# A change to a kernel

A Trainium2 kernel in Tile for eight cores. Each change is traced through the code before it is run; then its result is given, and at the end why.

## The inputs

From the reference program:

~~~python
kernel_name = 'mk_adj_ffn_d1_adj_r2_41131b'
~~~

The reference program's inputs, by name, type and shape, before any split over the cores:

~~~text
x: bfloat16 [1354, 256]
adj: bfloat16 [1354, 1354]
L0_gnn_W_sa: bfloat16 [256, 256]
L0_gnn_a_sa: bfloat16 [1, 512]
L0_gnn_W_gcnb: bfloat16 [256, 256]
L0_gnn_b_gcnb: bfloat16 [256]
L0_gnn_Wa: bfloat16 [1, 512]
L0_gnn_ba: bfloat16 [1]
L0_gnn_Wb: bfloat16 [1, 512]
L0_gnn_bb: bfloat16 [1]
L0_ffn_gate_w: bfloat16 [256, 16]
L0_ffn_routing_bias: bfloat16 [16]
L0_ffn_w1: bfloat16 [16, 256, 1365]
L0_ffn_w2: bfloat16 [16, 256, 1365]
L0_ffn_w3: bfloat16 [16, 1365, 256]
L0_ffn_sw1: bfloat16 [256, 1365]
L0_ffn_sw2: bfloat16 [256, 1365]
L0_ffn_sw3: bfloat16 [1365, 256]
~~~

## The kernel

This version passes the check below. Parts that the changes do not touch are left out, as marked.

~~~python
import concourse.bass as bass
from concourse import mybir
from concourse.masks import make_identity
BF = mybir.dt.bfloat16
F32 = mybir.dt.float32
ALU = mybir.AluOpType
ACT = mybir.ActivationFunctionType
AX = mybir.AxisListType
N, D, H, E = 1354, 256, 1365, 16
NT, LAST = 11, 74
OWN, HALF = 170, 85
HT = [128] * 10 + [85]
S, HS, NP, BIG, DUM = 256, 128, 5, 16384.0, 1360
TAB = DUM + S
FL = 340
PL = 256 + 16 + 4
U32, I32 = mybir.dt.uint32, mybir.dt.int32
ET = mybir.EngineType
def input_shard_spec():
    return {}
def kernel(tc, ins, outs):
    nc = tc.nc
    out = outs[0]
    x, adj = ins["x"], ins["adj"]
    with tc.sbuf_pool(name="const", bufs=1) as cp, \
         tc.sbuf_pool(name="work", bufs=2) as wp, \
         tc.sbuf_pool(name="wts", bufs=1) as wt:
        xa = cp.tile([128, NT, D], BF, name="xa")
        nc.sync.dma_start(out=xa[:, 0:4, :], in_=x[0:512, :].rearrange("(k p) d -> p k d", p=128))
        arow = cp.tile([4, 128], BF, name="arow")
# ... lines 31 to 35 left out
        xo = cp.tile([HALF, 2, D], BF, name="xo")
        nc.scalar.dma_start(out=xo[:], in_=x[bass.ds(start, OWN), :].rearrange("(h p) d -> p h d", p=HALF))
        wsa = cp.tile([128, 2, D], BF, name="wsa")
        nc.scalar.dma_start(out=wsa[:], in_=ins["L0_gnn_W_sa"].rearrange("(k p) d -> p k d", p=128))
        ao = cp.tile([HALF, 2, N], BF, name="ao")
        nc.scalar.dma_start(out=ao[:], in_=adj[bass.ds(start, OWN), :].rearrange("(h p) d -> p h d", p=HALF))
        prow = cp.tile([8, 128], BF, name="prow")
        for i, nm in enumerate(("L0_gnn_Wa", "L0_gnn_Wb")):
            nc.sync.dma_start(out=prow[4 * i:4 * i + 4, :], in_=ins[nm].rearrange("o (k p) -> (o k) p", p=128))
        wgc = cp.tile([128, 2, D], BF, name="wgc")
        nc.sync.dma_start(out=wgc[:], in_=ins["L0_gnn_W_gcnb"].rearrange("(k p) d -> p k d", p=128))
        bgc = cp.tile([HALF, D], BF, name="bgc")
        nc.sync.dma_start(out=bgc[:], in_=ins["L0_gnn_b_gcnb"].rearrange("(o d) -> o d", o=1).to_broadcast([HALF, D]))
        bab = cp.tile([HALF, 2], BF, name="bab")
        nc.sync.dma_start(out=bab[:, 0:1], in_=ins["L0_gnn_ba"].rearrange("(o d) -> o d", o=1).to_broadcast([HALF, 1]))
        nc.sync.dma_start(out=bab[:, 1:2], in_=ins["L0_gnn_bb"].rearrange("(o d) -> o d", o=1).to_broadcast([HALF, 1]))
        gw = cp.tile([128, 2, E], BF, name="gw")
        nc.sync.dma_start(out=gw[:], in_=ins["L0_ffn_gate_w"].rearrange("(k p) e -> p k e", p=128))
        rb = cp.tile([HALF, E], BF, name="rb")
        nc.sync.dma_start(out=rb[:], in_=ins["L0_ffn_routing_bias"].rearrange("(o d) -> o d", o=1).to_broadcast([HALF, E]))
        ident = cp.tile([128, 128], BF, name="ident")
        make_identity(nc, ident[:])
        ident32 = cp.tile([128, 128], F32, name="ident32")
        mhalf = cp.tile([128, 13], F32, name="mhalf")
        nc.vector.memset(mhalf[:], -0.5)
        ones = cp.tile([128, 128], BF, name="ones")
        nc.vector.memset(ones[:], 1.0)
        wz = cp.tile([128, 512], BF, name="wz")
        nc.vector.memset(wz[:], 0.0)
        st = cp.tile([128, 13, 6], F32, name="st")
        nc.vector.memset(st[:], 1.0)
        W = []
        for j in range(4):
            W.append((wt.tile([128, 2, H], BF, name=f"w1_{j}"), wt.tile([128, 2, H], BF, name=f"w2_{j}"), wt.tile([128, 11, D], BF, name=f"w3_{j}")))
        W += W[0:2]
        def load_expert(j, e, behind=None):
            w1, w2, w3 = W[j]
            if e is None:
                s1, s2_, s3 = ins["L0_ffn_sw1"], ins["L0_ffn_sw2"], ins["L0_ffn_sw3"]
            else:
                s1, s2_, s3 = (ins["L0_ffn_w%d" % i][bass.ds(e, 1)].rearrange("o a b -> (o a) b") for i in (1, 2, 3))
            ds = [nc.sync.dma_start(out=w1[:], in_=s1.rearrange("(k p) h -> p k h", p=128)),
# ... lines 78 to 80 left out
            if behind is not None:
                for d, b in zip(ds[:3], [behind] + ds):
                    tc.add_manual_dep(d.ins, b.ins.name, mybir.DependencyInfo(mybir.DependencyClass.Sync, mybir.DependencyReason.DATA), reason="rows first")
# ... lines 84 to 88 left out
        with gp as gp, man0:
            rows = [128] * 10 + [LAST]
            idle = gp.tile([128, 512], F32, name="idle")
            def warm(n):
                for _ in range(n):
                    nc.tensor.matmul(idle[:], lhsT=ones[:], rhs=wz[:], start=True, stop=True)
            rr = cp.tile([128, 13], F32, name="rr")
            nbs = cp.tile([128, 13], F32, name="nbs")
            def norm_a(st, rr, lo, hi, p=128):
                n = hi - lo
                dd = wp.tile([128, 13], F32, tag="ln_d")
                vv = wp.tile([128, 13], F32, tag="ln_v")
                nc.vector.tensor_tensor(out=dd[:p, :n], in0=st[:p, lo:hi, 1], in1=st[:p, lo:hi, 4], op=ALU.subtract)
                nc.vector.tensor_tensor(out=vv[:p, :n], in0=st[:p, lo:hi, 2], in1=st[:p, lo:hi, 5], op=ALU.add)
                nc.vector.scalar_tensor_tensor(out=dd[:p, :n], in0=dd[:p, :n], scalar=64.0, in1=dd[:p, :n], op0=ALU.mult, op1=ALU.mult)
                nc.vector.tensor_tensor(out=vv[:p, :n], in0=vv[:p, :n], in1=dd[:p, :n], op=ALU.add)
                nc.vector.tensor_scalar(out=vv[:p, :n], in0=vv[:p, :n], scalar1=1.0 / D, scalar2=1e-5, op0=ALU.mult, op1=ALU.add)
                nc.gpsimd.tensor_tensor(out=rr[:p, lo:hi], in0=vv[:p, :n], in1=mhalf[:p, :n], op=ALU.pow)
                nc.vector.tensor_tensor(out=sms[:p, lo:hi], in0=st[:p, lo:hi, 1], in1=st[:p, lo:hi, 4], op=ALU.add)
            sms = cp.tile([128, 13], F32, name="sms")
            def norm_b(st, rr, nbs, lo, hi, p=128):
                nc.vector.scalar_tensor_tensor(out=nbs[:p, lo:hi], in0=sms[:p, lo:hi], scalar=-0.5, in1=rr[:p, lo:hi], op0=ALU.mult, op1=ALU.mult)
            def normalize(eng, out, src, k, r, rr=rr, nbs=nbs):
                if eng is nc.scalar:
                    nc.scalar.activation(out=out, in_=src, func=ACT.Identity, scale=rr[:r, k:k + 1], bias=nbs[:r, k:k + 1])
                else:
                    eng.tensor_scalar(out=out, in0=src, scalar1=rr[:r, k:k + 1], scalar2=nbs[:r, k:k + 1], op0=ALU.mult, op1=ALU.add)
            xn = cp.tile([128, NT, D], BF, name="xn")
            xno = cp.tile([HALF, 2, D], BF, name="xno")
            pv = gp.tile([128, 512], F32, name="pv")
            nc.vector.memset(pv[:, 0:32], 0.0)
            psr = pv[:, 16:32]
            pm = pv[:HALF, 64:128]
            xT0 = cp.tile([128, 2 * NT, 128], BF, name="xT0")
            def flip_x(g):
                pt = gp.tile([128, 8, 128], BF, tag="tr", bufs=3)
                n = 8 if g < 2 else 6
                for i in range(n):
                    k, q = divmod(8 * g + i, 2)
                    nc.tensor.transpose(pt[:, i, :rows[k]], xa[:rows[k], k, q * 128:(q + 1) * 128], ident[:rows[k], :rows[k]])
                nf = n if g < 2 else 4
                nc.scalar.copy(out=xT0[:, 8 * g:8 * g + nf, :], in_=pt[:, :nf, :])
                if g == 2:
                    nc.scalar.copy(out=xT0[:, 20:22, :LAST], in_=pt[:, 4:6, :LAST])
            aT = cp.tile([128, NT, OWN], BF, name="aT")
            def flip_a(ks, copy):
                pt = gp.tile([128, 5, 2, 86], BF, tag="tr", bufs=3)
                n, r = len(ks), rows[ks[0]]
                for k in ks:
                    for h in range(2):
                        nc.tensor.transpose(pt[:r, k - ks[0], h, :HALF], ao[:, h, k * 128:k * 128 + r], ident[:HALF, :HALF])
                copy(out=aT[:r, ks[0]:ks[0] + n, :].rearrange("p k (h i) -> p k h i", h=2), in_=pt[:r, :n, :, :HALF])
            sr = cp.tile([128, NT], F32, name="sr")
            s99 = cp.tile([128, NT], F32, name="s99")
            s01 = cp.tile([128, NT], F32, name="s01")
            def s_right(lo, hi):
                nc.vector.tensor_tensor(out=sr[:, lo:hi], in0=psr[:, lo:hi], in1=rr[:, 2 + lo:2 + hi], op=ALU.mult)
                nc.vector.scalar_tensor_tensor(out=sr[:, lo:hi], in0=nbs[:, 2 + lo:2 + hi], scalar=vs[:], in1=sr[:, lo:hi], op0=ALU.mult, op1=ALU.add)
                nc.vector.tensor_scalar(out=s99[:, lo:hi], in0=sr[:, lo:hi], scalar1=0.99, scalar2=None, op0=ALU.mult)
                nc.vector.tensor_scalar(out=s01[:, lo:hi], in0=sr[:, lo:hi], scalar1=-0.01, scalar2=None, op0=ALU.mult)
            def xv(lo, hi):
                for k in range(lo, hi):
                    for q in range(2):
                        nc.tensor.matmul(psr[:rows[k], k:k + 1], lhsT=xT0[:, 2 * k + q, :rows[k]], rhs=vb[:, q, 1:2], start=(q == 0), stop=(q == 1))
            un = cp.tile([128, NT, OWN], F32, name="un")
            ex = cp.tile([128, NT, OWN], BF, name="ex")
            eT = cp.tile([128, NT, OWN], BF, name="eT")
            nz = cp.tile([128, NT, OWN], BF, name="nz")
            def score(lo, hi):
                for k in range(lo, hi):
                    r = rows[k]
                    nc.vector.tensor_scalar(out=un[:r, k, :], in0=l99[:r], scalar1=s99[:r, k:k + 1], scalar2=0.0, op0=ALU.add, op1=ALU.max)
                    nc.scalar.activation(out=ex[:r, k, :], in_=un[:r, k, :], func=ACT.Exp, scale=-1.0, bias=s01[:r, k:k + 1])
            def edges(lo, hi):
                nc.vector.tensor_scalar(out=nz[:rows[lo], lo:hi, :], in0=aT[:rows[lo], lo:hi, :], scalar1=0.0, scalar2=None, op0=ALU.not_equal)
            def mask(lo, hi):
                r = rows[lo]
                nc.vector.tensor_tensor(out=eT[:r, lo:hi, :], in0=nz[:r, lo:hi, :], in1=ex[:r, lo:hi, :], op=ALU.mult)
            pag = gp.tile([128, 2, OWN], F32, name="pag")
            peg = gp.tile([128, 2, OWN], F32, name="peg")
            def agg(dst, mat, q, order, fill=0):
                for n, k in enumerate(order):
                    nc.tensor.matmul(dst[:, q, :], lhsT=xn[:rows[k], k, q * 128:(q + 1) * 128], rhs=mat[:rows[k], k, :], start=(n == 0), stop=(n == NT - 1))
                    if n < 7:
                        warm(fill)
            onesm = cp.tile([HALF, 128], BF, name="onesm")
            nc.vector.memset(onesm[:], 1.0)
            um = cp.tile([HALF, 128], BF, name="um")
            nc.vector.memset(um[:], 1.0)
            valid = cp.tile([HALF, 16], BF, name="valid")
            nc.vector.memset(valid[:], 1.0)
            offs = cp.tile([128, NP], F32, name="offs")
            nc.vector.memset(offs[:, 0:2], BIG)
            one16 = cp.tile([128, E], F32, name="one16")
            nc.vector.memset(one16[:], 1.0)
            mine = cp.tile([HALF, 2, PL], BF, name="mine")
            nc.vector.memset(mine[:, :, D + E + 2:PL], 1.0)
            M = cp.tile([HALF, 17, E], BF, name="M")
            nc.vector.memset(M[:, 16, :], 0.0)
            ohs = cp.tile([128, NP, E], F32, name="ohs")
            gio = cp.tile([128, 8, 3], F32, name="gio")
            nc.gpsimd.iota(gio[:], pattern=[[1, 8], [8, 3]], base=0, channel_multiplier=0, allow_small_or_imprecise_dtypes=True)
            eoh = cp.tile([128, 2, E], F32, name="eoh")
            nc.gpsimd.iota(eoh[:], pattern=[[-1, 2], [1, E]], base=0, channel_multiplier=0, allow_small_or_imprecise_dtypes=True)
            auf = cp.tile([HALF, 2, 2], F32, name="auf")
            nc.gpsimd.iota(auf[:, :, 0], pattern=[[1, 2]], base=0, channel_multiplier=0, allow_small_or_imprecise_dtypes=True)
            nc.gpsimd.iota(auf[:, :, 1], pattern=[[0, 2]], base=0, channel_multiplier=1, allow_small_or_imprecise_dtypes=True)
            iof = cp.tile([128, S], F32, name="iof")
            nc.gpsimd.iota(iof[:], pattern=[[1, S]], base=0, channel_multiplier=0, allow_small_or_imprecise_dtypes=True)
            nc.gpsimd.affine_select(out=um[:], in_=um[:], pattern=[[1, 128]], compare_op=ALU.is_gt, fill=0.0, base=0, channel_multiplier=-1)
            vv = valid[:, 0:12].rearrange("p (r t) -> p r t", t=2)[:, :, 1]
            nc.gpsimd.affine_select(out=vv, in_=vv, pattern=[[0, 6]], compare_op=ALU.is_gt, fill=0.0, base=HALF - 1, channel_multiplier=-1)
            eio = cp.tile([128, E], F32, name="eio")
            nc.gpsimd.iota(eio[:], pattern=[[1, E]], base=0, channel_multiplier=0, allow_small_or_imprecise_dtypes=True)
            ndum = cp.tile([HS, 2], F32, name="ndum")
            nc.gpsimd.iota(ndum[:], pattern=[[-HS, 2]], base=-DUM, channel_multiplier=-1, allow_small_or_imprecise_dtypes=True)
            tab = nc.dram_tensor("tab", [TAB, PL], BF)
            acc = nc.dram_tensor("acc", [TAB, D], BF)
            zero = cp.tile([HALF, 4, PL], BF, name="zero")
            nc.gpsimd.memset(zero[:], 0.0)
            nc.vector.tensor_copy(out=ident32[:], in_=ident[:])
            g3 = cp.tile([128, 3], F32, name="g3")
            nc.vector.tensor_copy(out=g3[:], in_=gio[:, bass.ds(pid, 1), :].rearrange("p o j -> p (o j)"))
            c2 = cp.tile([128, 1], F32, name="c2")
# ... lines 213 to 215 left out
            iob = cp.tile([128, S], BF, name="iob")
            nc.vector.tensor_copy(out=iob[:], in_=iof[:])
            nc.vector.tensor_copy(out=mine[:, :, D + E:D + E + 2], in_=auf[:])
            def stats(lo, hi):
                for k in range(lo, hi):
                    nc.vector.bn_stats(out=st[:rows[k], 2 + k, :], in_=xa[:rows[k], k, :])
            warm(6)
            flip_x(0)
            stats(0, 4)
            for h in range(2):
                nc.vector.bn_stats(out=st[:HALF, h, :], in_=xo[:, h, :])
            norm_a(st, rr, 0, 2, HALF)
            cols = cp.tile([128, 3, 2, 2], BF, name="cols")
            pvb = gp.tile([128, 4], BF, tag="tr", bufs=3)
            nc.tensor.transpose(pvb[:], arow[:], ident[:4, :4])
            nc.scalar.copy(out=cols[:, 0].rearrange("p b c -> p (b c)"), in_=pvb[:])
            pw = gp.tile([128, 2, D], BF, tag="tr", bufs=3)
            for k in range(2):
                for q in range(2):
                    nc.tensor.transpose(pw[:, q, k * 128:(k + 1) * 128], wsa[:, k, q * 128:(q + 1) * 128], ident[:])
            wT = cp.tile([128, 2, D], BF, name="wT")
            nc.scalar.copy(out=wT[:], in_=pw[:])
            flip_x(1)
            flip_a(range(0, 5), nc.scalar.copy)
            stats(4, 6)
            norm_a(st, rr, 2, 8)
            for k in range(2):
                for q in range(2):
                    nc.tensor.matmul(pv[:, 2 * k:2 * k + 2], lhsT=wT[:, q, k * 128:(k + 1) * 128], rhs=cols[:, 0, :, q], start=(q == 0), stop=(q == 1))
            norm_b(st, rr, nbs, 0, 2, HALF)
            vb = cp.tile([128, 2, 2], BF, name="vb")
            nc.vector.tensor_copy(out=vb[:].rearrange("p k s -> p (k s)"), in_=pv[:, 0:4])
            for h in range(2):
                normalize(nc.vector, xno[:, h, :], xo[:, h, :], h, HALF)
            vlb = cp.tile([128, 2, 128], BF, name="vlb")
            nc.vector.tensor_copy(out=vlb[:], in_=vb[:, :, 0:1].to_broadcast([128, 2, 128]))
            flip_x(2)
            for k in range(2):
                nc.tensor.matmul(pv[:, 4:5], lhsT=ones[:], rhs=vb[:, k, 1:2], start=(k == 0), stop=(k == 1))
            xoT = cp.tile([128, 2, OWN], BF, name="xoT")
            pt = gp.tile([128, 2, 2, 86], BF, tag="tr", bufs=3)
            for k in range(2):
                for h in range(2):
                    nc.tensor.transpose(pt[:, k, h, :HALF], xno[:, h, k * 128:(k + 1) * 128], ident[:HALF, :HALF])
            nc.scalar.copy(out=xoT[:].rearrange("p k (h i) -> p k h i", h=2), in_=pt[:, :, :, :HALF])
            xv(0, NT)
            psl = gp.tile([128, OWN], F32, name="psl")
            for k in range(2):
                nc.tensor.matmul(psl[:], lhsT=vlb[:, k, :], rhs=xoT[:, k, :], start=(k == 0), stop=(k == 1))
            l99 = cp.tile([128, OWN], F32, name="l99")
            nc.scalar.activation(out=l99[:], in_=psl[:], func=ACT.Copy, scale=0.99)
            flip_a(range(5, 10), nc.scalar.copy)
            flip_a(range(10, 11), nc.scalar.copy)
            stats(6, 7)
            norm_b(st, rr, nbs, 2, 8)
            for k in range(0, 6):
                normalize(nc.gpsimd, xn[:, k, :], xa[:, k, :], 2 + k, 128)
            stats(7, 9)
            vs = cp.tile([128, 1], F32, name="vs")
            nc.vector.tensor_copy(out=vs[:], in_=pv[:, 4:5])
            s_right(0, 6)
            stats(9, NT)
            norm_a(st, rr, 8, 13)
            score(0, 3)
            edges(0, 5)
            score(3, 6)
            warm(4)
            for h in range(2):
                for k in range(2):
                    nc.tensor.matmul(pm[:, 12 + h:13 + h], lhsT=xoT[:, k, h * HALF:(h + 1) * HALF], rhs=vb[:, k, 0:1], start=(k == 0), stop=(k == 1))
            for k in range(2):
                nc.tensor.matmul(pv[:, 32:48], lhsT=ones[:], rhs=gw[:, k, :], start=(k == 0), stop=(k == 1))
            pvb = gp.tile([128, 8], BF, tag="tr", bufs=3)
            nc.tensor.transpose(pvb[:], prow[:], ident[:8, :8])
            nc.scalar.copy(out=cols[:, 1:3].rearrange("p a b c -> p (a b c)"), in_=pvb[:])
            norm_b(st, rr, nbs, 8, 13)
            s_right(6, NT)
            score(6, 8)
            mask(0, 5)
            score(8, NT)
            for k in range(6, NT):
                normalize(nc.gpsimd, xn[:rows[k], k, :], xa[:rows[k], k, :], 2 + k, rows[k])
            edges(5, 10)
            edges(10, 11)
            mask(5, 8)
            mask(8, 10)
            mask(10, 11)
            order = range(NT)
            agg(pag, aT, 0, order, 1)
            agg(pag, aT, 1, order)
            for q in range(4):
                nc.sync.dma_start(out=acc[q * 340:q * 340 + 340, :].rearrange("(s p) d -> p s d", p=HALF), in_=zero[:, :, 0:D])
            nc.sync.dma_start(out=acc[DUM:TAB, :].rearrange("(p k) d -> p k d", k=4), in_=zero[:64, 0:4, 0:D])
            nc.sync.dma_start(out=tab[DUM:TAB, :].rearrange("(p k) d -> p k d", k=4), in_=zero[:64, 0:4, :])
            gT = cp.tile([128, 2, OWN], BF, name="gT")
            nc.scalar.copy(out=gT[:], in_=pag[:])
            for h in range(2):
                hs = slice(h * HALF, (h + 1) * HALF)
                for k in range(4):
                    nc.tensor.matmul(pm[:, 2 * h:2 * h + 2], lhsT=(gT[:, k, hs] if k < 2 else xoT[:, k - 2, hs]), rhs=cols[:, 1:3].rearrange("p a b c -> p a (b c)")[:, :, k], start=(k == 0), stop=(k == 3))
            pb = gp.tile([HALF, 2, D], F32, tag="tr", bufs=3)
            for h in range(2):
                for k in range(2):
                    nc.tensor.matmul(pb[:, h, :], lhsT=gT[:, k, h * HALF:(h + 1) * HALF], rhs=wgc[:, k, :], start=(k == 0), stop=False)
                nc.tensor.matmul(pb[:, h, :], lhsT=ones[0:1, 0:HALF], rhs=bgc[0:1, :], start=False, stop=True)
            for h in range(2):
                for k in range(NT):
                    nc.tensor.matmul(pm[:, 8 + h:9 + h], lhsT=eT[:rows[k], k, h * HALF:(h + 1) * HALF], rhs=ones[:rows[k], 0:1], start=(k == 0), stop=(k == NT - 1))
            order = range(NT)
            agg(peg, eT, 0, order)
            g = cp.tile([HALF, 2, 2], F32, name="g")
            den = cp.tile([HALF, 2], F32, name="den")
            eps = cp.tile([HALF, 2], F32, name="eps")
            nc.scalar.activation(out=eps[:], in_=pm[:, 12:14], func=ACT.Exp, scale=0.01)
            nc.vector.tensor_tensor(out=g[:], in0=pm[:, 0:4].rearrange("p (h c) -> p h c", c=2), in1=bab[:].unsqueeze(1).to_broadcast([HALF, 2, 2]), op=ALU.add)
            nc.scalar.activation(out=g[:], in_=g[:], func=ACT.Tanh, scale=0.5)
            hT0 = cp.tile([128, 2, OWN], BF, name="hT0")
            nc.vector.tensor_copy(out=hT0[:, 0, :], in_=peg[:, 0, :])
            agg(peg, eT, 1, order)
            nc.vector.tensor_scalar(out=g[:], in0=g[:], scalar1=0.5, scalar2=0.5, op0=ALU.mult, op1=ALU.add)
            nc.vector.scalar_tensor_tensor(out=den[:], in0=eps[:], scalar=1e-5, in1=pm[:, 8:10], op0=ALU.mult, op1=ALU.add)
            nc.vector.reciprocal(out=den[:], in_=den[:])
            nc.vector.tensor_tensor(out=den[:], in0=den[:], in1=g[:, :, 0], op=ALU.mult)
            nc.vector.tensor_copy(out=hT0[:, 1, :], in_=peg[:, 1, :])
            zb = cp.tile([HALF, 2, D], F32, name="zb")
            for h in range(2):
                nc.scalar.activation(out=zb[:, h, :], in_=pb[:, h, :], func=ACT.Copy, scale=g[:, h, 1:2])
            pa = [gp.tile([HALF, D], F32, tag="tr", bufs=3, name="pa") for _ in range(2)]
            for k in range(2):
                for h in range(2):
                    nc.tensor.matmul(pa[h][:], lhsT=hT0[:, k, h * HALF:(h + 1) * HALF], rhs=wsa[:, k, :], start=(k == 0), stop=(k == 1))
            gw32 = cp.tile([128, 2, E], F32, name="gw32")
            nc.vector.scalar_tensor_tensor(out=gw32[:], in0=pv[:, 32:48].unsqueeze(1).to_broadcast([128, 2, E]), scalar=-1.0 / D, in1=gw[:], op0=ALU.mult, op1=ALU.add)
            x5 = cp.tile([HALF, 2, D], F32, name="x5")
            y = cp.tile([HALF, 2, D], F32, name="y")
            st2 = cp.tile([HALF, 2, 6], F32, name="st2")
            mv = cp.tile([HALF, 2, 2], F32, name="mv")
            rr2 = cp.tile([HALF, 2], F32, name="rr2")
            nbs2 = cp.tile([HALF, 2], F32, name="nbs2")
            yT = cp.tile([128, 2, OWN], F32, name="yT")
# ... lines 356 to 360 left out
            for h in range(2):
                hs = slice(h * HALF, (h + 1) * HALF)
                nc.vector.scalar_tensor_tensor(out=y[:, h, :], in0=zb[:, h, :], scalar=0.5, in1=x5[:, h, :], op0=ALU.mult, op1=ALU.add)
                nc.vector.bn_stats(out=st2[:, h, :], in_=y[:, h, :])
                pt = gp.tile([128, 2, HALF], F32, tag="tr", bufs=3)
                for k in range(2):
                    nc.tensor.transpose(pt[:, k, :], y[:, h, k * 128:(k + 1) * 128], ident32[:HALF, :HALF])
                nc.scalar.copy(out=yT[:, :, hs], in_=pt[:])
            for h in range(2):
                nc.vector.bn_aggr(out=mv[:, h, :], in_=st2[:, h, :])
            nc.vector.tensor_scalar(out=rr2[:], in0=mv[:, :, 1], scalar1=1e-5, scalar2=None, op0=ALU.add)
            nc.gpsimd.tensor_tensor(out=rr2[:], in0=rr2[:], in1=mhalf[:HALF, 0:2], op=ALU.pow)
            for h in range(2):
                hs = slice(h * HALF, (h + 1) * HALF)
                for k in range(2):
                    nc.tensor.matmul(pm[:, 16 + E * h:16 + E * (h + 1)], lhsT=yT[:, k, hs], rhs=gw32[:, k, :], start=(k == 0), stop=(k == 1))
            warm(5)
            lg = cp.tile([HALF, 2, E], F32, name="lg")
            exg = cp.tile([HALF, 2, E], F32, name="exg")
            m8 = cp.tile([HALF, 2, 8], F32, name="m8")
            nc.vector.scalar_tensor_tensor(out=nbs2[:], in0=mv[:, :, 0], scalar=-1.0, in1=rr2[:], op0=ALU.mult, op1=ALU.mult)
            for h in range(2):
                nc.vector.scalar_tensor_tensor(out=lg[:, h, :], in0=pm[:, 16 + E * h:16 + E * (h + 1)], scalar=rr2[:, h:h + 1], in1=rb[:], op0=ALU.mult, op1=ALU.add)
            normalize(nc.scalar, mine[:, 0, 0:D], y[:, 0, :], 0, HALF, rr2, nbs2)
            for h in range(2):
# ... lines 386 to 389 left out
            sm = cp.tile([HALF, 2], F32, name="sm")
# ... lines 391 to 394 left out
            xT = cp.tile([128, 2, OWN], BF, name="xT")
            for h in range(2):
                pt = gp.tile([128, 2, 86], BF, tag="tr", bufs=3)
                for k in range(2):
                    nc.tensor.transpose(pt[:, k, :HALF], mine[:, h, k * 128:(k + 1) * 128], ident[:HALF, :HALF])
                nc.vector.tensor_copy(out=xT[:, :, h * HALF:(h + 1) * HALF], in_=pt[:, :, :HALF])
            warm(2)
        pp = tc.psum_pool(name="ps", bufs=2)
        man = tc.manual_schedule(engines={ET.PE, ET.DVE, ET.Activation, ET.Pool})
        with pp as pp, man:
            every = cp.tile([HALF, 8, 2, PL], BF, name="every")
# ... lines 406 to 410 left out
            nc.sync.dma_start(out=tab[0:DUM, :].rearrange("(s p) d -> p s d", p=HALF), in_=ev)
            def steps(gen, n=100):
                for _ in range(n):
                    if next(gen, True):
                        break
            def weave(*gens):
                gens = list(gens)
                while gens:
                    for g in list(gens):
                        if next(g, True):
                            gens.remove(g)
                        yield
            def ffn_a(j, xt, n, fill=iter(()), per=0, hooks={}):
                w1, w2, w3 = W[j]
                hT = wp.tile([128, 11, S], BF, tag="hT")
                for t0 in range(0, 11, 2):
                    ts = list(range(t0, min(t0 + 2, 11)))
                    m, nt = HT[t0], len(ts)
                    pa = pp.tile([128, 2, S], F32, tag="a")
                    pb = pp.tile([128, 2, S], F32, tag="b")
                    for ps, wx in ((pa, w1), (pb, w2)):
                        for t in ts:
                            for k in range(2):
                                nc.tensor.matmul(ps[:m, t - t0, :n], lhsT=wx[:, k, t * 128:t * 128 + m], rhs=xt[:, k, :], start=(k == 0), stop=(k == 1))
                    sg = wp.tile([128, 2, S], F32, tag="sg", bufs=2)
                    nc.scalar.activation(out=sg[:m, :nt, :n], in_=pa[:m, :nt, :n], func=ACT.Silu)
                    nc.vector.tensor_tensor(out=hT[:m, t0:t0 + nt, :n], in0=sg[:m, :nt, :n], in1=pb[:m, :nt, :n], op=ALU.mult)
                    steps(fill, per)
                    hooks.get(t0 // 2, int)()
                return hT
            def ffn_b(j, hT, n, h):
                w3 = W[j][2]
                r = n // 2
                po = pp.tile([128, D], F32, tag="o")
                for t in range(11):
                    m = HT[t]
                    nc.tensor.matmul(po[:r], lhsT=hT[:m, t, h * r:(h + 1) * r], rhs=w3[:m, t, :], start=(t == 0), stop=(t == 10))
                return po
            def pick(j, eng):
                zs = wp.tile([HALF, 16, E], F32, tag="zs")
                eng.tensor_tensor(out=zs[:], in0=Z[:], in1=ohs[:HALF, j:j + 1, :].to_broadcast([HALF, 16, E]), op=ALU.mult)
                return zs
            yb = cp.tile([HALF, 2, D], BF, name="yb")
            prk = pp.tile([128, 17, E], F32, tag="tr")
            Z = cp.tile([HALF, 16, E], F32, name="Z")
            tot = cp.tile([128, E], F32, name="tot")
            def chosen():
                nc.vector.scalar_tensor_tensor(out=M[:, 0:16, :], in0=ev[:, :, D:D + E], scalar=0.0, in1=valid[:].unsqueeze(2).to_broadcast([HALF, 16, E]), op0=ALU.is_gt, op1=ALU.mult)
            def ranks():
                nc.tensor.matmul(prk[:].rearrange("p s e -> p (s e)"), lhsT=um[:], rhs=M[:].rearrange("p s e -> p (s e)"), start=True, stop=False)
                for s in range(16):
                    nc.tensor.matmul(prk[:, s + 1:17, :], lhsT=onesm[:], rhs=M[:, s:s + 1, :].to_broadcast([HALF, 16 - s, E]), start=False, stop=(s == 15))
            def picks():
                nc.vector.scalar_tensor_tensor(out=Z[:], in0=prk[:HALF, 0:16, :], scalar=-BIG, in1=M[:, 0:16, :], op0=ALU.add, op1=ALU.mult)
                nc.scalar.copy(out=tot[:], in_=prk[:, 16, :])
                zs.extend((pick(0, nc.vector), pick(1, nc.gpsimd)))
            zs = []
            hTs = ffn_a(0, xT, OWN, hooks={3: chosen, 4: lambda: (ranks(), picks())})
            eji = cp.tile([128, 4], I32, name="eji")
            def blocks():
                nb = cp.tile([128, E], F32, name="nb")
# ... lines 472 to 477 left out
                incl = cp.tile([128, E], F32, name="incl")
                nc.vector.tensor_tensor_scan(out=incl[:], data0=one16[:], data1=nb[:], initial=0.0, op0=ALU.mult, op1=ALU.add)
                yield
                excl = cp.tile([128, E], F32, name="excl")
# ... lines 482 to 484 left out
                lo = cp.tile([128, 3, E], F32, name="lo")
# ... lines 486 to 492 left out
                ej = cp.tile([128, 4], F32, name="ej")
# ... lines 494 to 501 left out
                b0 = cp.tile([128, 3], F32, name="b0")
# ... lines 503 to 511 left out
            def act_onehot(out, nq):
                n = out.shape[-1]
                sq = wp.tile([HALF, S], F32, tag="sq")
                nc.scalar.activation(out=sq[:, :n], in_=iob[:HALF, 0:n], func=ACT.Square, bias=nq)
                nc.scalar.activation(out=out, in_=sq[:, :n], func=ACT.Relu, scale=-1.0, bias=one16[:HALF, 0:1])
            def rows(j, zs):
                q = wp.tile([HALF, 16], F32, tag="q")
                nc.vector.reduce_sum(out=q[:], in_=zs[:], axis=AX.X)
                yield
                nc.vector.tensor_scalar(out=q[:], in0=q[:], scalar1=offs[:HALF, j:j + 1], scalar2=None, op0=ALU.add)
                pos[j]["q"] = q
                yield
            def index(j, pr, c, fetch):
                dm = wp.tile([HS, 2], F32, tag="dm")
                nc.vector.scalar_tensor_tensor(out=dm[:], in0=pr[:, :, c + 2], scalar=-1.0, in1=ndum[:], op0=ALU.add, op1=ALU.mult)
                yield
                rid = wp.tile([HS, 2], F32, tag="rid")
                nc.vector.scalar_tensor_tensor(out=rid[:], in0=pr[:, :, c], scalar=float(HALF), in1=dm[:], op0=ALU.mult, op1=ALU.add)
                yield
                ri = wp.tile([HS, 2], I32, tag="ri", bufs=3)
                nc.vector.tensor_tensor(out=ri[:], in0=pr[:, :, c + 1], in1=rid[:], op=ALU.add)
                pos[j].update(ri=ri)
                if fetch:
                    xg = wp.tile([HS, 2, PL], BF, tag="xg", bufs=3)
                    for h in range(2):
                        g = nc.gpsimd.indirect_dma_start(out=xg[:, h, :], out_offset=None, in_=tab[:, :], in_offset=bass.IndirectOffsetOnAxis(ap=ri[:, h:h + 1].bitcast(U32), axis=0))
                    pos[j].update(xg=xg, g=g)
                yield
            def onehot(j, zs, pool):
                if zs is None:
                    zs = pick(j, nc.gpsimd)
                    yield
                yield from rows(j, zs)
                q = pos[j]["q"]
                hh = wp.tile([HALF, 16, 2], F32, tag="hh")
                nc.vector.tensor_scalar(out=hh[:, :, 1], in0=q[:], scalar1=float(HS), scalar2=None, op0=ALU.is_ge)
                yield
                qi = wp.tile([HALF, 16], F32, tag="qi")
                nc.vector.scalar_tensor_tensor(out=qi[:], in0=hh[:, :, 1], scalar=-float(HS), in1=q[:], op0=ALU.mult, op1=ALU.add)
                A = wp.tile([HALF, 16, HS], BF, tag="A")
                for s in range(pool):
                    nc.gpsimd.tensor_scalar(out=A[:, s, :], in0=iob[:HALF, 0:HS], scalar1=qi[:, s:s + 1], scalar2=None, op0=ALU.is_equal)
                yield
                nc.vector.tensor_scalar(out=hh[:, :, 0], in0=q[:], scalar1=float(HS), scalar2=None, op0=ALU.is_lt)
                yield
                rb = wp.tile([HALF, 16, 2, 3], BF, tag="rb")
                nc.vector.tensor_tensor(out=rb[:], in0=ev[:, :, D + E:D + E + 3].unsqueeze(2).to_broadcast([HALF, 16, 2, 3]), in1=hh[:].unsqueeze(3).to_broadcast([HALF, 16, 2, 3]), op=ALU.mult)
                yield
                for s in range(pool, 16):
                    nc.vector.tensor_scalar(out=A[:, s, :], in0=iob[:HALF, 0:HS], scalar1=qi[:, s:s + 1], scalar2=None, op0=ALU.is_equal)
                    yield
                pos[j].update(A=A, rb=rb, order=list(range(pool, 16)) + list(range(pool)))
            def locate(j):
                A, rb = pos[j]["A"], pos[j]["rb"]
                pr = pp.tile([HS, 2, 3], F32, tag="tr")
                for n, s in enumerate(pos[j]["order"]):
                    nc.tensor.matmul(pr[:].rearrange("p h c -> p (h c)"), lhsT=A[:, s, :], rhs=rb[:, s].rearrange("p h c -> p (h c)"), start=(n == 0), stop=(n == 15))
                yield from index(j, pr, 0, True)
            def weights(j):
                w16 = pos[j]["xg"][:, :, D:D + E] if j else pos[j]["pr"][:, :, 0:E]
                wv = wp.tile([HS, 2, E], F32, tag="wv")
                nc.vector.tensor_tensor(out=wv[:], in0=w16, in1=ohs[:HS, j:j + 1, :].to_broadcast([HS, 2, E]), op=ALU.mult)
                yield
                ws = wp.tile([HS, 2], F32, tag="ws", bufs=3)
                nc.vector.reduce_sum(out=ws[:], in_=wv[:], axis=AX.X)
                pos[j].update(ws=ws, ys=wp.tile([HS, 2, D], BF, tag="ys", name="ys"))
                yield
            def flip(j):
                xg = pos[j]["xg"]
                xt = wp.tile([128, 2, S], BF, tag="xtg")
                for k, copy in enumerate((nc.vector.tensor_copy, nc.scalar.copy)):
                    pt = pp.tile([128, S], BF, tag="tr")
                    for h in range(2):
                        nc.tensor.transpose(pt[:, h * HS:(h + 1) * HS], xg[:, h, k * 128:(k + 1) * 128], ident[:HS, :HS])
                    copy(out=xt[:, k, :], in_=pt[:])
                return xt
            def put(j, h, po):
                ys, ri = pos[j]["ys"], pos[j]["ri"]
                nc.scalar.activation(out=ys[:, h, :], in_=po[:HS], func=ACT.Copy, scale=pos[j]["ws"][:, h:h + 1])
                d = nc.gpsimd.indirect_dma_start(out=acc[:, :], out_offset=bass.IndirectOffsetOnAxis(ap=ri[:, h:h + 1].bitcast(U32), axis=0), in_=ys[:, h, :], in_offset=None, compute_op=ALU.add)
                pos[j]["d%d" % h] = d
                if h:
                    tc.declare_no_dep(d.ins, pos[j]["d0"].ins, reason="disjoint rows")
            steps(rows(0, zs[0]))
            pos_s = [ffn_b(0, hTs, OWN, 0)]
            q0 = pos[0]["q"]
            nq0 = cp.tile([HALF, 16], F32, name="nq0")
            nc.vector.tensor_scalar(out=nq0[:], in0=q0[:], scalar1=-1.0, scalar2=None, op0=ALU.mult)
            P = wp.tile([HALF, 16, S], BF, tag="P", bufs=1)
# ... lines 601 to 604 left out
            for s in range(10):
                nc.vector.tensor_scalar(out=P[:, s, :], in0=iob[:HALF], scalar1=q0[:, s:s + 1], scalar2=None, op0=ALU.is_equal)
            pos_s.append(ffn_b(0, hTs, OWN, 1))
            px = [pp.tile([128, S], F32, tag="tr", name="px") for _ in range(2)]
            for k, s in [(k, s) for s in range(8) for k in range(2)] + [(k, s) for k in range(2) for s in range(8, 16)]:
                nc.tensor.matmul(px[k][:], lhsT=ev[:, s, k * 128:(k + 1) * 128], rhs=P[:, s, :], start=(s == 0), stop=(s == 15))
            for h in range(2):
                nc.scalar.copy(out=zb[:, h, :], in_=pos_s[h][:HALF])
            f1, fb = onehot(1, zs[1], 7), blocks()
            fw = weave(f1, fb)
            steps(fw, 21)
            xt = wp.tile([128, 2, S], BF, tag="xtg")
            nc.scalar.copy(out=xt[:, 0, :], in_=px[0][:])
            nc.vector.tensor_copy(out=xt[:, 1, 0:HS], in_=px[1][:, 0:HS])
            nc.scalar.copy(out=xt[:, 1, HS:S], in_=px[1][:, HS:S])
            def load_dynamic(j):
                e = nc.values_load(eji[0:1, j - 2:j - 1], engines=[ET.SP], min_val=0, max_val=E - 1)
                load_expert(j + 1, e, pos[j - 1]["g"])
            for h in range(2):
                nc.gpsimd.tensor_tensor(out=yb[:, h, :], in0=zb[:, h, :], in1=y[:, h, :], op=ALU.add)
            nc.sync.dma_start(out=acc[bass.ds(pid * OWN, OWN), :].rearrange("(h p) d -> p h d", p=HALF), in_=yb[:])
            pr0 = pp.tile([HS, 2, E + 3], F32, tag="o")
            pos[0]["pr"] = pr0
            def zero_rows(h):
                for s in range(16):
                    nc.tensor.matmul(pr0[:, h, :], lhsT=P[:, s, h * HS:(h + 1) * HS], rhs=ev[:, s, D:D + E + 3], start=(s == 0), stop=(s == 15))
            def chain(*gens):
                for g in gens:
                    yield from g
            def out_b(j, hT, mid=lambda: None):
                po = ffn_b(j + 1, hT, S, 0)
                mid()
                xt = flip(j + 1) if j + 1 < NP - 1 else None
                put(j, 0, po)
                put(j, 1, ffn_b(j + 1, hT, S, 1))
                return xt
            zero_rows(0)
            steps(fw)
            f2, f3 = onehot(2, None, 5), onehot(3, None, 4)
            f = weave(locate(1), f2)
            hT = ffn_a(1, xt, S, f, 4, {1: lambda: zero_rows(1), 3: lambda: (steps(index(0, pr0, E, False)), steps(weights(0)))})
            xt = out_b(0, hT, lambda: steps(f, 4))
            load_dynamic(2)
            steps(f)
            f = weave(locate(2), f3)
            hT = ffn_a(2, xt, S, f, 4)
            load_dynamic(3)
            steps(weights(1))
            xt = out_b(1, hT, lambda: steps(f, 4))
            steps(f)
            hT = ffn_a(3, xt, S, chain(locate(3), weights(2)), 2)
            xt = out_b(2, hT)
            hT = ffn_a(4, xt, S, weights(3), 1)
            out_b(3, hT)
            more = nc.values_load(eji[0:1, 3:4], min_val=0, max_val=1)
            with tc.If(more > 0):
                load_dynamic(4)
                steps(onehot(4, None, 4))
                steps(locate(4))
                xt = flip(4)
                steps(weights(4))
                hT = ffn_a(5, xt, S)
                out_b(4, hT)
            gat = [cp.tile([HALF, 8, D], BF, name="gat%d" % i) for i in range(2)]
            parts = [t[:HALF, 0:8, :] for t in (xa, xn)]
            shard = cp.tile([HALF, 2, D], BF, name="shard")
# ... lines 671 to 686 left out
~~~

## The check

Each version is built for the chip and then run in the instruction-level simulator with its race detector on. The run must end, and the outputs must be finite and agree with the reference within bounds. A version can fail by a data race, a semaphore race, a deadlock, NaN or inf, wrong values, a read of memory that it has not written, or a refusal by the build. The simulator fills memory that was never written with NaN and refuses most reads of bytes that still belong to an earlier tile. Tile gives a tile its slot at its first write; tiles of one tag take their slots in the order in which the code first writes them, while other ready work may be reordered; a deadlock over slots is found when the kernel is built. The race detector takes semaphore waits and drains, with what follows from them, as order. Queue order serves between TensorE's matmuls and transposes, except in the row-tile case below; on another engine it does not order a compute instruction's write after an earlier compute instruction's read, whatever the distance. It also counts as data races, when nothing orders them, two engines on one PSUM bank and 32-partition quadrant, reads included; two matmuls from different row tiles of one tiling mode into one bank and quadrant; and two Pool instructions in which different Q7 cores both read or both write the same 16 partitions, the cores being counted from each operand's start partition. A wait on an engine's compute instruction covers its earlier compute instructions. Most reads of SBUF or PSUM bytes last written under another tensor's name are refused, padding included.

## Change 1, to the kernel above

~~~diff
--- before.py
+++ after.py
@@ -94,18 +94,19 @@
                     nc.tensor.matmul(idle[:], lhsT=ones[:], rhs=wz[:], start=True, stop=True)
             rr = cp.tile([128, 13], F32, name="rr")
             nbs = cp.tile([128, 13], F32, name="nbs")
-            def norm_a(st, rr, lo, hi, p=128):
+            sms = cp.tile([128, 13], F32, name="sms")
+            def norm_a(lo, hi, p, between):
                 n = hi - lo
                 dd = wp.tile([128, 13], F32, tag="ln_d")
                 vv = wp.tile([128, 13], F32, tag="ln_v")
                 nc.vector.tensor_tensor(out=dd[:p, :n], in0=st[:p, lo:hi, 1], in1=st[:p, lo:hi, 4], op=ALU.subtract)
                 nc.vector.tensor_tensor(out=vv[:p, :n], in0=st[:p, lo:hi, 2], in1=st[:p, lo:hi, 5], op=ALU.add)
                 nc.vector.scalar_tensor_tensor(out=dd[:p, :n], in0=dd[:p, :n], scalar=64.0, in1=dd[:p, :n], op0=ALU.mult, op1=ALU.mult)
+                between()
                 nc.vector.tensor_tensor(out=vv[:p, :n], in0=vv[:p, :n], in1=dd[:p, :n], op=ALU.add)
+                nc.vector.tensor_tensor(out=sms[:p, lo:hi], in0=st[:p, lo:hi, 1], in1=st[:p, lo:hi, 4], op=ALU.add)
                 nc.vector.tensor_scalar(out=vv[:p, :n], in0=vv[:p, :n], scalar1=1.0 / D, scalar2=1e-5, op0=ALU.mult, op1=ALU.add)
                 nc.gpsimd.tensor_tensor(out=rr[:p, lo:hi], in0=vv[:p, :n], in1=mhalf[:p, :n], op=ALU.pow)
-                nc.vector.tensor_tensor(out=sms[:p, lo:hi], in0=st[:p, lo:hi, 1], in1=st[:p, lo:hi, 4], op=ALU.add)
-            sms = cp.tile([128, 13], F32, name="sms")
             def norm_b(st, rr, nbs, lo, hi, p=128):
                 nc.vector.scalar_tensor_tensor(out=nbs[:p, lo:hi], in0=sms[:p, lo:hi], scalar=-0.5, in1=rr[:p, lo:hi], op0=ALU.mult, op1=ALU.mult)
             def normalize(eng, out, src, k, r, rr=rr, nbs=nbs):
@@ -141,9 +142,11 @@
             sr = cp.tile([128, NT], F32, name="sr")
             s99 = cp.tile([128, NT], F32, name="s99")
             s01 = cp.tile([128, NT], F32, name="s01")
-            def s_right(lo, hi):
+            def s_right(lo, hi, between):
                 nc.vector.tensor_tensor(out=sr[:, lo:hi], in0=psr[:, lo:hi], in1=rr[:, 2 + lo:2 + hi], op=ALU.mult)
+                between[0]()
                 nc.vector.scalar_tensor_tensor(out=sr[:, lo:hi], in0=nbs[:, 2 + lo:2 + hi], scalar=vs[:], in1=sr[:, lo:hi], op0=ALU.mult, op1=ALU.add)
+                between[1]()
                 nc.vector.tensor_scalar(out=s99[:, lo:hi], in0=sr[:, lo:hi], scalar1=0.99, scalar2=None, op0=ALU.mult)
                 nc.vector.tensor_scalar(out=s01[:, lo:hi], in0=sr[:, lo:hi], scalar1=-0.01, scalar2=None, op0=ALU.mult)
             def xv(lo, hi):
@@ -224,7 +227,9 @@
             stats(0, 4)
             for h in range(2):
                 nc.vector.bn_stats(out=st[:HALF, h, :], in_=xo[:, h, :])
-            norm_a(st, rr, 0, 2, HALF)
+            norm_a(0, 2, HALF, lambda: stats(4, 5))
+            stats(5, 6)
+            norm_a(2, 8, 128, lambda: stats(6, 7))
             cols = cp.tile([128, 3, 2, 2], BF, name="cols")
             pvb = gp.tile([128, 4], BF, tag="tr", bufs=3)
             nc.tensor.transpose(pvb[:], arow[:], ident[:4, :4])
@@ -237,8 +242,6 @@
             nc.scalar.copy(out=wT[:], in_=pw[:])
             flip_x(1)
             flip_a(range(0, 5), nc.scalar.copy)
-            stats(4, 6)
-            norm_a(st, rr, 2, 8)
             for k in range(2):
                 for q in range(2):
                     nc.tensor.matmul(pv[:, 2 * k:2 * k + 2], lhsT=wT[:, q, k * 128:(k + 1) * 128], rhs=cols[:, 0, :, q], start=(q == 0), stop=(q == 1))
@@ -266,19 +269,17 @@
             nc.scalar.activation(out=l99[:], in_=psl[:], func=ACT.Copy, scale=0.99)
             flip_a(range(5, 10), nc.scalar.copy)
             flip_a(range(10, 11), nc.scalar.copy)
-            stats(6, 7)
+            stats(7, 8)
             norm_b(st, rr, nbs, 2, 8)
             for k in range(0, 6):
                 normalize(nc.gpsimd, xn[:, k, :], xa[:, k, :], 2 + k, 128)
-            stats(7, 9)
+            stats(8, 9)
             vs = cp.tile([128, 1], F32, name="vs")
             nc.vector.tensor_copy(out=vs[:], in_=pv[:, 4:5])
-            s_right(0, 6)
-            stats(9, NT)
-            norm_a(st, rr, 8, 13)
-            score(0, 3)
+            s_right(0, 6, (lambda: stats(9, 10), lambda: stats(10, NT)))
+            norm_a(8, 13, 128, lambda: score(0, 1))
+            score(1, 6)
             edges(0, 5)
-            score(3, 6)
             warm(4)
             for h in range(2):
                 for k in range(2):
@@ -289,14 +290,12 @@
             nc.tensor.transpose(pvb[:], prow[:], ident[:8, :8])
             nc.scalar.copy(out=cols[:, 1:3].rearrange("p a b c -> p (a b c)"), in_=pvb[:])
             norm_b(st, rr, nbs, 8, 13)
-            s_right(6, NT)
+            s_right(6, NT, (lambda: edges(5, 10), lambda: edges(10, 11)))
             score(6, 8)
             mask(0, 5)
             score(8, NT)
             for k in range(6, NT):
                 normalize(nc.gpsimd, xn[:rows[k], k, :], xa[:rows[k], k, :], 2 + k, rows[k])
-            edges(5, 10)
-            edges(10, 11)
             mask(5, 8)
             mask(8, 10)
             mask(10, 11)
@@ -307,6 +306,7 @@
                 nc.sync.dma_start(out=acc[q * 340:q * 340 + 340, :].rearrange("(s p) d -> p s d", p=HALF), in_=zero[:, :, 0:D])
             nc.sync.dma_start(out=acc[DUM:TAB, :].rearrange("(p k) d -> p k d", k=4), in_=zero[:64, 0:4, 0:D])
             nc.sync.dma_start(out=tab[DUM:TAB, :].rearrange("(p k) d -> p k d", k=4), in_=zero[:64, 0:4, :])
+            agg(peg, eT, 0, order)
             gT = cp.tile([128, 2, OWN], BF, name="gT")
             nc.scalar.copy(out=gT[:], in_=pag[:])
             for h in range(2):
@@ -318,28 +318,26 @@
                 for k in range(2):
                     nc.tensor.matmul(pb[:, h, :], lhsT=gT[:, k, h * HALF:(h + 1) * HALF], rhs=wgc[:, k, :], start=(k == 0), stop=False)
                 nc.tensor.matmul(pb[:, h, :], lhsT=ones[0:1, 0:HALF], rhs=bgc[0:1, :], start=False, stop=True)
-            for h in range(2):
-                for k in range(NT):
-                    nc.tensor.matmul(pm[:, 8 + h:9 + h], lhsT=eT[:rows[k], k, h * HALF:(h + 1) * HALF], rhs=ones[:rows[k], 0:1], start=(k == 0), stop=(k == NT - 1))
-            order = range(NT)
-            agg(peg, eT, 0, order)
+            hT0 = cp.tile([128, 2, OWN], BF, name="hT0")
+            nc.vector.tensor_copy(out=hT0[:, 0, :], in_=peg[:, 0, :])
             g = cp.tile([HALF, 2, 2], F32, name="g")
             den = cp.tile([HALF, 2], F32, name="den")
             eps = cp.tile([HALF, 2], F32, name="eps")
             nc.scalar.activation(out=eps[:], in_=pm[:, 12:14], func=ACT.Exp, scale=0.01)
             nc.vector.tensor_tensor(out=g[:], in0=pm[:, 0:4].rearrange("p (h c) -> p h c", c=2), in1=bab[:].unsqueeze(1).to_broadcast([HALF, 2, 2]), op=ALU.add)
             nc.scalar.activation(out=g[:], in_=g[:], func=ACT.Tanh, scale=0.5)
-            hT0 = cp.tile([128, 2, OWN], BF, name="hT0")
-            nc.vector.tensor_copy(out=hT0[:, 0, :], in_=peg[:, 0, :])
             agg(peg, eT, 1, order)
+            for h in range(2):
+                for k in range(NT):
+                    nc.tensor.matmul(pm[:, 8 + h:9 + h], lhsT=eT[:rows[k], k, h * HALF:(h + 1) * HALF], rhs=ones[:rows[k], 0:1], start=(k == 0), stop=(k == NT - 1))
             nc.vector.tensor_scalar(out=g[:], in0=g[:], scalar1=0.5, scalar2=0.5, op0=ALU.mult, op1=ALU.add)
             nc.vector.scalar_tensor_tensor(out=den[:], in0=eps[:], scalar=1e-5, in1=pm[:, 8:10], op0=ALU.mult, op1=ALU.add)
             nc.vector.reciprocal(out=den[:], in_=den[:])
             nc.vector.tensor_tensor(out=den[:], in0=den[:], in1=g[:, :, 0], op=ALU.mult)
+            zb = cp.tile([HALF, 2, D], F32, name="zb")
+            for h in range(2):
+                nc.scalar.activation(out=zb[:, h, :], in_=pb[:, h, :], func=ACT.Copy, scale=g[:, h, 1:2])
             nc.vector.tensor_copy(out=hT0[:, 1, :], in_=peg[:, 1, :])
-            zb = cp.tile([HALF, 2, D], F32, name="zb")
-            for h in range(2):
-                nc.scalar.activation(out=zb[:, h, :], in_=pb[:, h, :], func=ACT.Copy, scale=g[:, h, 1:2])
             pa = [gp.tile([HALF, D], F32, tag="tr", bufs=3, name="pa") for _ in range(2)]
             for k in range(2):
                 for h in range(2):
@@ -361,11 +359,12 @@
             for h in range(2):
                 hs = slice(h * HALF, (h + 1) * HALF)
                 nc.vector.scalar_tensor_tensor(out=y[:, h, :], in0=zb[:, h, :], scalar=0.5, in1=x5[:, h, :], op0=ALU.mult, op1=ALU.add)
-                nc.vector.bn_stats(out=st2[:, h, :], in_=y[:, h, :])
                 pt = gp.tile([128, 2, HALF], F32, tag="tr", bufs=3)
                 for k in range(2):
                     nc.tensor.transpose(pt[:, k, :], y[:, h, k * 128:(k + 1) * 128], ident32[:HALF, :HALF])
                 nc.scalar.copy(out=yT[:, :, hs], in_=pt[:])
+            for h in range(2):
+                nc.vector.bn_stats(out=st2[:, h, :], in_=y[:, h, :])
             for h in range(2):
                 nc.vector.bn_aggr(out=mv[:, h, :], in_=st2[:, h, :])
             nc.vector.tensor_scalar(out=rr2[:], in0=mv[:, :, 1], scalar1=1e-5, scalar2=None, op0=ALU.add)
@@ -435,7 +434,7 @@
                     sg = wp.tile([128, 2, S], F32, tag="sg", bufs=2)
                     nc.scalar.activation(out=sg[:m, :nt, :n], in_=pa[:m, :nt, :n], func=ACT.Silu)
                     nc.vector.tensor_tensor(out=hT[:m, t0:t0 + nt, :n], in0=sg[:m, :nt, :n], in1=pb[:m, :nt, :n], op=ALU.mult)
-                    steps(fill, per)
+                    steps(fill, per[t0 // 2] if isinstance(per, tuple) else per)
                     hooks.get(t0 // 2, int)()
                 return hT
             def ffn_b(j, hT, n, h):
@@ -642,15 +641,15 @@
             steps(fw)
             f2, f3 = onehot(2, None, 5), onehot(3, None, 4)
             f = weave(locate(1), f2)
-            hT = ffn_a(1, xt, S, f, 4, {1: lambda: zero_rows(1), 3: lambda: (steps(index(0, pr0, E, False)), steps(weights(0)))})
-            xt = out_b(0, hT, lambda: steps(f, 4))
+            hT = ffn_a(1, xt, S, f, (4, 4, 4, 3, 2, 0), {1: lambda: zero_rows(1)})
+            xt = out_b(0, hT, lambda: steps(weave(chain(index(0, pr0, E, False), weights(0)), f), 11))
             load_dynamic(2)
             steps(f)
             f = weave(locate(2), f3)
-            hT = ffn_a(2, xt, S, f, 4)
+            hT = ffn_a(2, xt, S, f, (4, 4, 4, 2, 2, 0))
             load_dynamic(3)
             steps(weights(1))
-            xt = out_b(1, hT, lambda: steps(f, 4))
+            xt = out_b(1, hT, lambda: steps(f, 6))
             steps(f)
             hT = ffn_a(3, xt, S, chain(locate(3), weights(2)), 2)
             xt = out_b(2, hT)
~~~

### Trace

1. Hunks in order.
- norm_a: loses the `st, rr` parameters, gains `between`; `sms` is created before it and written before the pow.
- s_right: takes two callbacks.
- Statistics: norm_a(2, 8) moves up next to norm_a(0, 2); stats calls are split over st columns 6 to 12; score(0, 1) goes into norm_a(8, 13); edges(5, 10) and edges(10, 11) go into s_right(6, NT).
- agg(peg, eT, 0) goes ahead of the gT copy; the hT0[:, 0] copy goes up; the pm[:, 8:10] matmuls go behind agg(peg, eT, 1); zb goes ahead of hT0[:, 1].
- bn_stats of y leaves the transpose loop.
- ffn_a accepts a tuple `per`; index(0) and weights(0) move from hook 3 into out_b(0)'s `mid`; the second `mid` takes 6 steps.

2. Does each norm_a read st columns already filled? stats(lo, hi) writes column 2 + k. stats(0, 4) fills 2 to 5 and the xo loop fills 0 and 1. norm_a(0, 2, HALF) reads 0 and 1; its callback fills 6. stats(5, 6) fills 7. norm_a(2, 8) reads 2 to 7, all filled, and its callback fills 8. Then stats(7, 8) fills 9, stats(8, 9) fills 10, and the s_right callbacks fill 11 and 12. norm_a(8, 13) reads 8 to 12. Column 12 has 74 rows of statistics, and `nc.vector.memset(st[:], 1.0)` covers the rest. No column is missed or repeated.

3. Names: st, rr and sms exist before the first call. The local `vv` of norm_a does not touch the later `vv` over `valid`. `rows` is still the list when these callbacks run, because `def rows(j, zs)` comes later. The ln_d and ln_v tags have two slots each and three uses; the third vv waits for the first's Pool pow, which depends on nothing from that third call. The loads of later xa chunks are in omitted lines.

4. Do the callbacks see a finished s99? s_right(0, 6) writes s99 and s01 columns 0 to 5 before norm_a(8, 13) starts, so score(0, 1) inside it reads column 0 after its write. score(1, 6) covers the rest. `vs` is copied just before s_right(0, 6), and norm_b(2, 8) has written the nbs columns. For s_right(6, NT), norm_b(8, 13) supplies columns 8 to 12; the callbacks need only aT[5:11], which flip_a filled. mask(0, 5) still reads edges(0, 5), and mask(5, 8), (8, 10), (10, 11) follow both moved edges.

5. Does interleaving make DVE and Pool wait on each other? DVE supplies vv to the first two pows; Pool runs those, then the xn normalizes of k = 0 to 5, which need norm_b(2, 8) on DVE. DVE's norm_b(8, 13) needs Pool's third pow, whose vv DVE issued earlier. Every wait points backwards in the written order. Pool operands keep start partition 0, so each Q7 core keeps its own partitions.

6. peg: q = 0 occupies bytes 0 to 679 per partition and q = 1 bytes 680 to 1359, one bank. agg(peg, eT, 0) now runs n = 0 to 10 and closes before pm, pb and q = 1 begin. q = 1's start clears written-bits over the bank; as the Trainium skill states for `first_mm`, bits are cleared and data kept. The finished q = 0 half is safe. `order = range(NT)` remains above the agg(pag) calls, so the removed second assignment leaves no unbound name. eT comes from the masks, written earlier.

7. Is peg read by DVE while PE writes it? The hT0[:, 0] copy is written before agg(peg, eT, 1), so that group waits for the copy. The copy needs only agg(peg, eT, 0).

8. Late den group: pm is columns 64 to 127 of pv. Columns 0 to 3 and 12 to 13 are complete. eps on ACT and the g add on DVE now read them before the den matmuls, so PE waits for both. eps needs the earlier pm[:, 12:14] and pm[:, 0:4] matmuls on the same bank; g needs pm[:, 0:4] and bab. Neither needs anything behind the den group on PE. Then `den` on DVE waits for k = 10 of h = 1, and hT0[:, 1] follows. PE order is agg(peg, 0), pm 0:4, pb, agg(peg, 1), den group, pa: acyclic. The den start flags clear bits of the bank, but no pv group is open, and columns 32 to 47 keep the data that gw32 reads.

9. zb scales by g[:, h, 1:2]; the 0.5/0.5 tensor_scalar on g is written before it, so the value is final. Slots of tag tr: pb, two pa, then two pt. The first pt takes pb's slot, released by zb; the second takes a pa slot. The pa readers are in omitted lines 356 to 360, whose place before that loop is unchanged.

10. bn_stats: both st2 halves are written before bn_aggr reads them, and y is not rewritten between. This closes at once.

11. Tuple length: t0 is 0, 2, 4, 6, 8, 10, so indices are 0 to 5 and both tuples have six entries. A zero entry makes `range(0)`.

12. Step counts for the first weave: locate(1) gives 3 yields and an end; f2, onehot(2, None, 5), gives 1 + 2 + 1 + 1 + 1 + 1 + 11 = 18 yields and an end; 23 steps in all. ffn_a(1) takes 4 + 4 + 4 + 3 + 2 = 17. locate(1) makes xg on step 5, before flip(1). In `mid` the combined weave alternates: steps 1, 3, 5, 7, 9 run index(0)'s three yields and weights(0)'s two; step 11 ends the chain. f gets 5, reaching 22, and `steps(f)` finishes.

13. Would 11 steps be too few for put(0, 0)? It needs ri, ws and ys. ri arrives at step 5, ws and ys at step 9. Dropping the outer weave does not close f, since f is advanced with next and the variable still holds it.

14. PSUM tag o, two slots: pos_s[0], pos_s[1], pr0 in the first, po of h = 0 in the second, then po of h = 1 in the first. That last write needs pr0's readers done; they now sit in `mid`, written before put(0, 1, ...). zero_rows(1) at hook 1 completes pr0 before index(0). DVE needs only zero_rows to serve it.

15. Tags dm, rid, ri, wv, ws, ys: locate(1)'s index still precedes index(0), then locate(2), so the slot order is as before. ri has three slots: ri1, ri0, ri2; ri3 reuses ri0 after put(0), which comes before ffn_a(3).

16. Second weave: f3 has 7 + 12 = 19 yields and an end, with locate(2) 24 steps; 16 + 6 = 22, and `steps(f)` takes the rest. xg of 2 exists at step 5, before load_dynamic(3) and flip(2). A(3) reuses A(1)'s slot after locate(1)'s matmuls.

17. No fault was found. The riskiest access is the late read of pr0, closed by `mid()` standing between the two ffn_b calls and by the fifth chain step falling at 9 of 11. Next is the den group in the shared pv bank, closed by all its groups being complete. The forecast is a pass, with the omitted lines as remaining doubt.

Verdict before the run: it passes the check (chance of passing: 90 in 100).

### Result

The version passed the check.

## Why change 1 passed

A near version read memory that it had not written, or went out of bounds:

~~~text
concourse.bass_interp.WorkerFailure: Worker process crashed during simulation: 1 (exit code 1), 2 (exit code 1), 3 (exit code 1), 4 (exit code 1), 5 (exit code 1), 6 (exit code 1), 7 (exit code 1), 8 (exit code 1)
Worker 1 raised RuntimeError: Attempt to read data for sbuf tensor hT0_529 (id: 81) accessed memory that's uninitialized
(The other workers' errors are in this exception's `raised`, and on stderr.)
~~~

From that version to this one:

~~~diff
--- before.py
+++ after.py
@@ -338,9 +338,9 @@
             for h in range(2):
                 nc.scalar.activation(out=zb[:, h, :], in_=pb[:, h, :], func=ACT.Copy, scale=g[:, h, 1:2])
+            nc.vector.tensor_copy(out=hT0[:, 1, :], in_=peg[:, 1, :])
             pa = [gp.tile([HALF, D], F32, tag="tr", bufs=3, name="pa") for _ in range(2)]
             for k in range(2):
                 for h in range(2):
                     nc.tensor.matmul(pa[h][:], lhsT=hT0[:, k, h * HALF:(h + 1) * HALF], rhs=wsa[:, k, :], start=(k == 0), stop=(k == 1))
-            nc.vector.tensor_copy(out=hT0[:, 1, :], in_=peg[:, 1, :])
             gw32 = cp.tile([128, 2, E], F32, name="gw32")
             nc.vector.scalar_tensor_tensor(out=gw32[:], in0=pv[:, 32:48].unsqueeze(1).to_broadcast([128, 2, E]), scalar=-1.0 / D, in1=gw[:], op0=ALU.mult, op1=ALU.add)
~~~

The place that could break is `hT0`. The change moves both of its copies: `hT0[:, 0, :]`, already ahead of `agg(peg, eT, 1, order)`, goes up ahead of `eps` and the `g` add, and `hT0[:, 1, :]` goes behind the `zb` activations. The `pa` matmuls read `lhsT=hT0[:, k, ...]` for k = 0 and k = 1, so both halves need a writer earlier in the traced order. `nc.vector.tensor_copy(out=hT0[:, 1, :], in_=peg[:, 1, :])` still stands before `pa = [...]`, and behind `agg(peg, eT, 1, order)`, which writes its source.

In the near version that copy stands after the `pa` matmuls. The k = 1 matmuls then have no earlier write of those bytes to wait for, and the simulator reports `hT0_529` "accessed memory that's uninitialized". The message names the tensor but not the reading instruction; the copy moves past the `pa` matmuls alone, so the k = 1 `pa` matmuls are the reads that lost their writer. The rule comes from the code's order together with the message: Tile derives a read-after-write wait only from a write traced earlier.

The other moved reads also keep their writers ahead: `den` follows the `pm[:, 8 + h:9 + h]` matmuls, and `zb` follows the final `tensor_scalar` on `g`.

On a chip. No chip run of this version is shown, and a pass in the simulator leaves that open.

The trace in hindsight. The forecast was right, but the deciding pair was only brushed. Step 8 says "hT0[:, 1] follows" and lists `pa` last on PE, without checking that this copy precedes the k = 1 read. Step 17 ranked the `pr0` read as riskiest; that read is sound. Step 6 says group 0 "closes before pm, pb and q = 1 begin"; the `pm[:, 12 + h:13 + h]` matmuls are issued before `agg(peg, eT, 0, order)`, so it holds only for the later `pm` groups. The counts in steps 12 and 16 recompute: 23 and 24 weave steps, 17 + 5 and 16 + 6 taken. The pass settles the doubts about omitted lines 356 to 360 and the later `xa` loads for the simulator only.

To carry over. When a change reorders the copies that fill separate halves of one tile, check for each half that its write stands in the code before the first matmul that reads it.
